# A change to a kernel

A Trainium2 kernel in raw Bass. Each change is traced through the code before it is run; then its result is given, and at the end why.

## The inputs

The reference program's inputs, by name, type and shape:

~~~text
x: float32 [3125, 128]
src: int32 [100000]
dst: int32 [100000]
edge_attr_64: float32 [100000, 64]
edge_type_16: int32 [100000]
L0_gnn_We1: float32 [320, 32]
L0_gnn_be1: float32 [32]
L0_gnn_We2: float32 [32, 128]
L0_gnn_be2: float32 [128]
L0_gnn_Wn1: float32 [256, 64]
L0_gnn_bn1: float32 [64]
L0_gnn_Wn2: float32 [64, 128]
L0_gnn_bn2: float32 [128]
L1_gnn_W: float32 [128, 128]
L1_gnn_a_src: float32 [4, 32]
L1_gnn_a_tgt: float32 [4, 32]
L2_gnn_W: float32 [128, 128]
L2_gnn_a_left: float32 [16, 8]
L2_gnn_a_right: float32 [16, 8]
L2_gnn_bias: float32 [128]
L3_gnn_bases: float32 [8, 128, 128]
L3_gnn_coefficients: float32 [16, 8]
L3_gnn_w_self: float32 [128, 128]
~~~

## The kernel

This version passes the check below. Parts that the changes do not touch are left out, as marked.

~~~python
from contextlib import ExitStack
import concourse.bass as bass
from concourse import mybir
ALU = mybir.AluOpType
ACT = mybir.ActivationFunctionType
AX = mybir.AxisListType
F32 = mybir.dt.float32
I32 = mybir.dt.int32
BF16 = mybir.dt.bfloat16
F16 = mybir.dt.float16
P = 128
N_NODES = 3125
N_BINS = -(-N_NODES // P)
# ... lines 14 to 16 left out
D = 128
N_EDGES = 100000
SORT_P = 125
SORT_J = N_EDGES // SORT_P
TILES = 4
BLOCK = TILES * P
N_BLOCKS = (N_EDGES + N_BINS * (BLOCK - 1)) // BLOCK
UNROLL = 10
N_BLOCKS = -(-N_BLOCKS // UNROLL) * UNROLL
N_POS = N_BLOCKS * BLOCK
EDGE_D = 64
# ... lines 28 to 33 stand in the diff
WORDS = 1024
CHUNK = 4
DUMMIES = CHUNK - 1
CHUNKS = (SORT_J + N_BINS * DUMMIES) // CHUNK
N_TILES = N_BLOCKS * TILES
TILE_ROWS = -(-N_TILES // P)
N_SLOT_ROWS = TILE_ROWS * P * (P // CHUNK)
KEY_BIT, INDEX_BIT, FLAG = 18, 2, 1
def pipeline(eng, stages):
    deepest = max(lag for lag, _ in stages)
    head = -(-(deepest + UNROLL) // UNROLL) * UNROLL
    def step(k):
        for lag, fn in stages:
            if 0 <= k - lag < N_BLOCKS:
                fn(k - lag, (k - lag) // UNROLL, (k - lag) % UNROLL)
    for k in range(head):
        step(k)
    with eng.Fori(head // UNROLL, N_BLOCKS // UNROLL) as i:
        for c in range(UNROLL):
            for lag, fn in stages:
                at = c - lag
                fn(i * UNROLL + at, i + at // UNROLL, at % UNROLL)
    for k in range(N_BLOCKS, N_BLOCKS + deepest):
        step(k)
class Shared:
    pass
class Chain:
    def __init__(self, eng, sem):
        self.eng, self.sem, self.n = eng, sem, 0
    def do(self, ins):
        self.n += 1
        ins.then_inc(self.sem, 1)
        self.eng.wait_ge(self.sem, self.n)
class Core:
# ... lines 68 to 76 left out
    def sb(self, name, shape, dt=F32):
        return self.ctx.enter_context(self.nc.sbuf_tensor(f"{self.tag}_{name}", shape, dt))
    def ps(self, name, shape=(P, 512)):
        return self.ctx.enter_context(self.nc.psum_tensor(f"{self.tag}_ps_{name}", list(shape), F32))
    def sem(self, name):
        self.taken.append(self.nc.alloc_semaphore(name=f"{self.tag}_s_{name}"))
        return self.taken[-1]
    def sems(self, name, n):
        return [self.sem(f"{name}{i}") for i in range(n)]
    def block(self):
        return self.ctx.enter_context(self.nc.Block())
def constants(nc, g):
    with Core(nc, "con") as c:
        s_c = c.sem("c")
        block = c.block()
        @block.gpsimd
        def _(gp):
            ch = Chain(gp, s_c)
            ch.do(gp.memset(g.ident[:], 0.0))
            ch.do(gp.affine_select(out=g.ident[:], in_=g.ident[:], compare_op=ALU.not_equal, fill=1.0,
                                   base=0, pattern=[[-1, P]], channel_multiplier=1))
            ch.do(gp.memset(g.ones[:], 1.0))
            ch.do(gp.affine_select(out=g.earlier[:], in_=g.ones[:], compare_op=ALU.is_gt, fill=0.0,
                                   base=0, pattern=[[1, P]], channel_multiplier=-1))
            ch.do(gp.iota(g.iota[:], pattern=[[1, P]], base=1, channel_multiplier=0,
# ... lines 102 to 115 stand in the diff
        (g.w1[:], args["W1"]), (g.w2[:], args["W2"]),
        (g.a1[:, 0, :], args["a_src"].rearrange("h f -> (h f)").partition_broadcast(P)),
        (g.a1[:, 1, :], args["a_tgt"].rearrange("h f -> (h f)").partition_broadcast(P)),
        (g.a2[:, 0, :], args["a_left"].rearrange("c h -> (c h)").partition_broadcast(P)),
        (g.a2[:, 1, :], args["a_right"].rearrange("c h -> (c h)").partition_broadcast(P)),
# ... lines 121 to 137 left out
def block_tables(v, ch, g, sort, turn, bins_i, bins_f, starts):
# ... lines 139 to 147 left out
    v.sem_inc(s_row, 1)
# ... lines 149 to 216 left out
def chunk_places(v, ch, g, sort, words, turn):
    s_row, s_col, s_past, s_tab = turn
    per_tile = P // CHUNK
    total, before = sort.p_total[:, 0:N_BINS], sort.p_before[0:SORT_P, 0:N_BINS]
# ... lines 221 to 226 left out
    v.sem_inc(s_row, 1)
# ... lines 228 to 246 left out
    v.sem_inc(s_past, 1)
    v.wait_ge(s_tab, 1)
    for n, (at, to) in enumerate(TILE_HALVES):
        ch.do(v.tensor_single_scalar(g.bin_s[:, at:to], sort.p_pos[n][0:1, 0:to - at], float(N_BINS - 1), ALU.min))
def tile_products(pe, g, sort, turn):
    s_row, s_col, s_past, s_tab = turn
    pe.wait_ge(s_row, 1)
    pe.transpose(sort.p_total[0:N_BINS, P:2 * P], sort.upto[:], g.ident[:]).then_inc(s_col, 1)
    pe.wait_ge(s_past, 1)
    for n, (at, to) in enumerate(TILE_HALVES):
        mm = pe.matmul(sort.p_pos[n][:, 0:to - at], g.ones[0:N_BINS, :], sort.past_tiles[:, at:to],
                       start=True, stop=True)
# ... lines 259 to 265 stand in the diff
            v.wait_ge(s_pos, a - PICKS + 1)
        v.scalar_tensor_tensor(sort.pick[:, a % PICKS, :], sort.rank[:, a, :], sort.base[0:SORT_P, a:a + 1],
                               sort.in_bin[:, a, :], ALU.add, ALU.mult).then_inc(s_pick, 1)
    v.wait_ge(s_pos, N_BINS)
    for n, half in enumerate(HALVES):
        ch.do(v.tensor_copy(pos_i[:, half], sort.p_pos[n][0:SORT_P, 0:SORT_J // 2]))
def sum_bins(pe, g, sort, s_pick, s_pos):
    for a in range(N_BINS):
        pe.wait_ge(s_pick, a + 1)
        for n, half in enumerate(HALVES):
            mm = pe.matmul(sort.p_pos[n][0:SORT_P, 0:SORT_J // 2], g.ident[0:SORT_P, 0:SORT_P],
                           sort.pick[:, a % PICKS, half], start=(a == 0), stop=(a == N_BINS - 1))
        mm.then_inc(s_pos, 1)
def as_blocks(rec_dram):
    return rec_dram.rearrange("(k p t) w -> p k (t w)", p=P, t=TILES)
def slot_tiles(rec_s_dram):
    return rec_s_dram[0:N_SLOT_ROWS, :].rearrange("(c q s) w -> q c (s w)", q=P, s=P // CHUNK)
def order_edges(nc, g, args, edges_dram, rec_d_dram):
    with Core(nc, "ord") as c:
# ... lines 285 to 289 left out
        sort.bin_f, sort.hot = c.sb("bin_f", [SORT_P, SORT_J], BF16), c.sb("hot", [SORT_P, SORT_J])
        sort.in_bin = c.sb("in_bin", [SORT_P, N_BINS, SORT_J], BF16)
        sort.p_pos = [c.ps(f"pos{n}") for n in range(2)]
        pos_i = c.sb("pos_i", [SORT_P, SORT_J], I32)
        ranks = c.sb("rank", [P, N_BINS, SORT_J], F16)
        sort.rank = ranks[0:SORT_P]
# ... lines 296 to 301 stand in the diff
        sort.counts = c.sb("counts", [SORT_P, N_BINS + 1])
        sort.blocks_i = c.sb("blocks_i", [P, N_BINS], I32)
        sort.blocks, sort.upto, sort.base, sort.step = (
            c.sb(n, [P, N_BINS]) for n in ("blocks", "upto", "base", "step"))
        sort.past, sort.none = c.sb("past", [N_BINS, 2, N_BLOCKS]), c.sb("none", [P, N_BLOCKS])
        sort.cols = c.sb("cols", [N_BINS, 2])
        bins_f = c.sb("bins_f", [P, N_BLOCKS])
        down = c.sb("down", [SORT_P, 1])
        recs = c.sb("recs", [SORT_P, SORT_J, DW], I32)
        dst_f, id_f = (recs[:, :, w].bitcast(F32) for w in (1, 3))
        sort.chunks, sort.lack, sort.bins_left = (c.sb(n, [SORT_P, N_BINS]) for n in ("chunks", "lack", "bins_left"))
        sort.chunks_i = c.sb("chunks_i", [SORT_P, N_BINS], I32)
        sort.dummy, sort.dummy_i = c.sb("dummy", [SORT_P, N_BINS, DUMMIES]), c.sb("dummy_i", [SORT_P, N_BINS, DUMMIES], I32)
        sort.off = c.sb("off", [P, N_BINS + 1])
        sort.key_i, sort.key = c.sb("key_i", [P, CHUNKS], I32), c.sb("key", [P, CHUNKS])
        bases, coef = c.sb("bases", [D, N_BASES, D]), c.sb("coef", [P, N_REL * N_BASES])
# ... lines 318 to 326 stand in the diff
        @block.sync
        def _(sp):
            loads = weight_loads(g, args)
            for tile, key in ((dst_i, "dst"), (src_i, "src"), (type_i, "type")):
                sp.dma_start(tile[:], args[key].rearrange(by_edge, p=SORT_P)).then_inc(s_in, 16)
# ... lines 332 to 335 left out
            sp.dma_start(bases[:], args["bases"].rearrange("b i o -> i b o")).then_inc(s_w, 16)
            sp.dma_start(coef[:], args["coefficients"].rearrange("r b -> (r b)").partition_broadcast(P)
                         ).then_inc(s_w, 16)
            for tile, array in loads:
                sp.dma_start(tile, array).then_inc(s_node, 16)
            sp.dma_start(g.X[0:LAST, FULL, :], args["x"][FULL * P:N_NODES, :]).then_inc(s_node, 16)
            sp.wait_ge(s_recs, 1)
            sp.dma_start(edges_dram.rearrange("(p j) w -> p (j w)", p=SORT_P),
                         recs[:].rearrange("p j w -> p (j w)")).then_inc(s_out, 16)
            sp.wait_ge(s_emp, 3)
            sp.dma_start(slot_tiles(g.rec_s_dram), g.slots[:]).then_inc(s_em, 16)
            sp.dma_start(as_blocks(rec_d_dram), g.rec_d[:].rearrange("p (k t) w -> p k (t w)", t=TILES)
                         ).then_inc(s_em, 16)
            sp.wait_ge(s_out, 16)
            sp.wait_ge(s_em, 32)
            sp.wait_ge(s_node, 16 * (len(loads) + 1))
            sp.wait_ge(s_flag, 1)
# ... lines 353 to 362 stand in the diff
            ch.do(v.tensor_copy(next_f[:], next_i[:]))
            ch.do(v.tensor_copy(recs[:, :, 0], src_i[:]))
            ch.do(v.tensor_copy(dst_f, dst_i[:]))
            v.wait_ge(s_id, 1)
            ch.do(v.tensor_copy(id_f, pos_i[:]))
            ch.do(v.tensor_copy(recs[:, :, 2], pos_i[:]))
            v.sem_inc(s_recs, 1)
            ch.do(v.tensor_tensor(sort.hot[:, 0:SORT_J - 1], dst_f[:, 0:SORT_J - 1], dst_f[:, 1:SORT_J], ALU.is_gt))
            ch.do(v.tensor_tensor(sort.hot[:, SORT_J - 1:SORT_J], dst_f[:, SORT_J - 1:SORT_J], next_f[:], ALU.is_gt))
            ch.do(v.tensor_reduce(down[:], sort.hot[:], AX.X, ALU.max))
            bin_numbers(v, ch, sort, dst_i)
            bin_counts(v, ch, sort)
            ch.do(v.tensor_copy(sort.counts[:, N_BINS:N_BINS + 1], down[:]))
            v.sem_inc(s_cnt, 1)
# ... lines 377 to 382 stand in the diff
            v.sem_inc(s_flag, 1)
            unsorted = v.value_load(g.unsorted[0:1, 0:1], min_val=0, max_val=1)
            with v.If(unsorted > 0):
                s_u = Chain(v, s_vu)
                bin_ranks(v, s_u, sort)
                positions(v, s_u, sort, pos_i, s_upick, s_upos)
# ... lines 389 to 394 stand in the diff
            ch.do(v.tensor_scalar(sort.bins_left[:], g.iota_blocks[0:SORT_P, 0:N_BINS], -1.0, float(N_BINS),
                                  ALU.mult, ALU.add))
            pack_words(v, ch, sort, src_i, dst_i, type_i, words)
            bin_numbers(v, ch, sort, src_i)
            bin_counts(v, ch, sort)
            pad_words(v, ch, g, sort, words)
            v.sem_inc(s_cnt, 1)
# ... lines 402 to 422 left out
        def _(gp):
            gp.iota(pos_i[:], pattern=[[1, SORT_J]], base=0,
                    channel_multiplier=SORT_J).then_inc(s_id, 1)
            gp.memset(g.slots[:], FLAG).then_inc(s_emp, 1)
            gp.memset(g.rec_d[:], 0).then_inc(s_emp, 1)
            gp.wait_ge(s_emp, 2)
            gp.memset(g.rec_d[:, :, 1:2].bitcast(F32), float(-2 * N_ROWS)).then_inc(s_emp, 1)
# ... lines 430 to 433 left out
            for r in range(0, N_REL, 4):
                wall = g.wall[:, r:r + 4, :]
# ... lines 436 to 442 left out
            unsorted = gp.value_load(g.unsorted[0:1, 0:1], min_val=0, max_val=1)
            with gp.If(unsorted > 0):
                gp.wait_ge(s_done, 1)
                gp.wait_ge(s_em, 32)
# ... lines 447 to 453 stand in the diff
def chunk(g, j):
    return g.words[:].rearrange("p (c w) -> p c w", w=CHUNK)[:, j, :]
def scatter_by_source(gp, g, phase, s_sc):
    for j in range(*SCATTER[phase]):
        gp.indirect_dma_start(g.rec_s_dram, bass.IndirectOffsetOnAxis(g.pos_s[:, j:j + 1], axis=0),
                              chunk(g, j), None).then_inc(s_sc, 16)
def scattered(sp, phase, s_sc):
    first, end = SCATTER[phase]
    if end > first:
        sp.wait_ge(s_sc, 16 * (end - first))
def layer_norm(v, ch, g, s_var, s_std):
    full = [P, N_BINS, D]
# ... lines 466 to 471 left out
    v.sem_inc(s_var, 1)
# ... lines 473 to 476 left out
def node_phase(nc, g, layer, tables):
    with Core(nc, f"n{layer}") as c:
# ... lines 479 to 482 left out
        s_var, s_std, s_h, s_v = c.sem("var"), c.sem("std"), c.sem("h"), c.sem("v")
        s_t, s_tc, s_w, s_wc, s_m, s_mc, s_tab = (c.sem(n) for n in ("t", "tc", "w", "wc", "m", "mc", "tab"))
        s_row, s_ma, s_sc = (c.sem(n) for n in "row ma sc".split())
# ... lines 486 to 488 left out
        if layer in (1, 2):
# ... lines 490 to 610 left out
        def _(sp):
            if layer == 3:
                rows = tables.rearrange("(a n r) f -> a n (r f)", a=N_BINS, n=P)
# ... lines 614 to 625 left out
def rec_f(rec, k):
    return rec[:, bass.ds(k * TILES, TILES), 1:2].bitcast(F32).broadcast_to([P, TILES, P])
def slot_fields(v, ch, g, s_in, s_dec, s_turn, s_out, banks):
    shape = [P, TILE_ROWS, P]
    row_i, loc_i, flag_i = (g.TMP[:, n * TILE_ROWS:(n + 1) * TILE_ROWS, :].bitcast(I32) for n in range(3))
    row, loc, flag = (g.H[:, n * TILE_ROWS:(n + 1) * TILE_ROWS, :] for n in range(3))
# ... lines 632 to 639 left out
    v.sem_inc(s_dec, 1)
    for n, (at, to) in enumerate(SLOT_PARTS):
        v.wait_ge(s_turn, n + 1)
        v.tensor_copy(g.row_s[:, at * P:to * P], banks[n][:, 0:(to - at) * P]).then_inc(s_out, 1)
    for n, (at, to) in enumerate(SLOT_PARTS):
        v.wait_ge(s_turn, n + 3)
        v.tensor_single_scalar(g.loc_s[:, at * P:to * P], banks[n][:, 0:(to - at) * P], 1.0, ALU.add).then_inc(s_out, 1)
    v.wait_ge(s_out, 4)
SLOT_PARTS = ((0, 4), (4, TILE_ROWS))
def turn_fields(pe, g, s_dec, s_turn, s_out, banks):
    pe.wait_ge(s_dec, 1)
    for field in range(2):
        for n, (at, to) in enumerate(SLOT_PARTS):
            if field:
                pe.wait_ge(s_out, n + 1)
            for c in range(at, to):
                mm = pe.transpose(banks[n][:, (c - at) * P:(c - at + 1) * P], g.H[:, field * TILE_ROWS + c, :],
                                  g.ident[:])
            mm.then_inc(s_turn, 1)
def ge(eng, sem, value):
    if isinstance(value, int) and value <= 0:
        return
    eng.wait_ge(sem, value)
def tick(eng, sem):
    eng.sem_inc(sem, 1)
def gather_stages(act, gp, rec, words, index, rows, tables, s_ix, s_g, s_tick, s_free):
    per = 16 * TILES * len(rows)
    def lay(k, q, b):
        ge(act, s_g[b], q * per)
        for n, w in enumerate(words):
            ins = act.copy(index[b][:, n, :], rec[:, bass.ds(k * TILES, TILES), w])
        ins.then_inc(s_ix, 1)
    def gather(k, q, b):
        ge(gp, s_free, k - (UNROLL - 1))
        gp.wait_ge(s_ix, k + 1)
        tick(gp, s_tick)
        for n in range(len(rows)):
            for t in range(TILES):
# ... lines 678 to 714 stand in the diff
                    for t in range(TILES):
# ... lines 716 to 727 stand in the diff
            def records_to(k):
# ... lines 729 to 833 stand in the diff
                v.wait_ge(s_r[b], 16 * (q + 1))
                v.tensor_scalar(own[b % 2][:], edge, g.first[:, bass.ds(k, 1)], None, ALU.is_ge).then_inc(s_own, 1)
# ... lines 836 to 856 stand in the diff
def add_sum(v, g, bin_of, p_sum, width, ring, s_sum, s_acc, s_tick):
    def fn(k, q, b):
        bank = p_sum if ring == 1 else p_sum[b % ring]
        v.wait_ge(s_sum, k + 1)
        ge(v, s_acc, k)
        a = bin_register(v, bin_of, k, s_tick)
        there = g.acc[:, bass.ds(a, 1), 0:width]
        v.tensor_tensor(there, there, bank[:, 0:width].unsqueeze(1), ALU.add).then_inc(s_acc, 1)
    return fn
def finish(nc, g, layer, out=None):
    with Core(nc, f"f{layer}") as c:
        s_v, s_sum, s_o = c.sem("v"), c.sem("sum"), c.sem("o")
        block = c.block()
        @block.vector
        def _(v):
            ch = Chain(v, s_v)
            if layer in (1, 2):
                heads = 4 if layer == 1 else 8
                f = D // heads
                acc = g.acc[:, :, 0:heads * (f + 1)].rearrange("p a (h f) -> p a h f", h=heads)
# ... lines 877 to 880 left out
                for a in range(N_BINS):
                    ins = v.tensor_tensor(tmp[:, a], acc[:, a, :, 0:f],
                                          den[:, a, :].unsqueeze(2).broadcast_to([P, heads, f]), ALU.mult)
                ch.do(ins)
                if layer == 2:
                    ch.do(v.tensor_tensor(g.TMP[:], g.TMP[:],
# ... lines 887 to 892 stand in the diff
            @block.sync
            def _(sp):
                sp.wait_ge(s_sum, 1)
                sp.dma_start(out[0:FULL * P, :].rearrange("(a b) f -> b a f", b=P), g.X[:, 0:FULL, :]).then_inc(s_o, 16)
                sp.dma_start(out[FULL * P:N_NODES, :], g.X[0:LAST, FULL, :]).then_inc(s_o, 16)
# ... lines 898 to 902 left out
def relation_sum(nc, g):
    with Core(nc, "rel") as c:
        hot = [c.sb(f"hot{b}", [P, TILES, P]) for b in range(UNROLL)]
        index = [c.sb(f"index{b}", [P, 1, TILES], I32) for b in range(UNROLL)]
        row = [c.sb(f"row{b}", [P, TILES, D]) for b in range(UNROLL)]
        p_sum = [c.ps(f"sum{b}") for b in range(2)]
        s_g, s_tick = c.sems("g", UNROLL), c.sem("tick")
        s_ix, s_init, s_hot, s_sum, s_part, s_acc = (c.sem(n) for n in "ix init hot sum part acc".split())
        block = c.block()
        io = (g.row_s[:].unsqueeze(2), (0,), index, (row,), (g.tab3,), s_ix, s_g, s_tick, s_sum)
        @block.gpsimd
        def _(gp):
            gp.memset(g.acc[:, :, 0:D], 0.0).then_inc(s_init, 1)
# ... lines 916 to 920 left out
        def _(pe):
            def mm_sum(k, q, b):
                ge(pe, s_acc, k - 1)
                pe.wait_ge(s_hot, k + 1)
                pe.wait_ge(s_g[b], 16 * TILES * (q + 1))
                for t in range(TILES):
                    mm = pe.matmul(p_sum[b % 2][:, t * D:(t + 1) * D], hot[b][:, t, :], row[b][:, t, :],
                                   start=True, stop=True)
                mm.then_inc(s_sum, 1)
            pipeline(pe, [(0, mm_sum)])
        @block.vector
        def _(v):
            v.wait_ge(s_init, 1)
            def make_hot(k, q, b):
# ... lines 935 to 952 left out
def segment_max(nc, g, staged):
    HEADS, W = 4, 132
    with Core(nc, "max") as c:
        hot = [c.sb(f"hot{b}", [P, TILES, P]) for b in range(UNROLL)]
        index = [c.sb(f"index{b}", [P, 1, TILES], I32) for b in range(UNROLL)]
        row = [c.sb(f"row{b}", [P, TILES, W]) for b in range(UNROLL)]
# ... lines 959 to 961 left out
        p_hot = [c.ps(f"hot{b}") for b in range(2)]
        p_s = [c.ps(f"s{h}") for h in range(HEADS)]
        s_g, s_st, s_tick = c.sems("g", UNROLL), c.sems("st", UNROLL), c.sem("tick")
        s_ix, s_init, s_hot, s_turn, s_mask, s_all, s_red, s_top = (
            c.sem(n) for n in "ix init hot turn mask all red top".split())
        s_used = c.sem("used")
        block = c.block()
        io = (g.rec_d, (0,), index, (row,), (g.tab1,), s_ix, s_g, s_tick, s_used)
# ... lines 970 to 1035 left out
def target_terms(nc, g):
    H = 4
# ... lines 1038 to 1056 left out
def attention_sum(nc, g, layer, staged):
    heads = 4 if layer == 1 else 8
    f = D // heads
    W = heads * (f + 1)
    T = 2 * heads if layer == 1 else heads
    with Core(nc, f"att{layer}") as c:
        hot = [c.sb(f"hot{b}", [P, TILES, P]) for b in range(UNROLL)]
        index = [c.sb(f"index{b}", [P, 1, TILES], I32) for b in range(UNROLL)]
        row = [c.sb(f"row{b}", [P, TILES, heads, f + 1]) for b in range(UNROLL)]
        hot_t = [c.sb(f"hot_t{b}", [P, BLOCK]) for b in range(2)]
# ... lines 1067 to 1071 left out
        p_hot = [c.ps(f"hot{b}") for b in range(2)]
        p_t = [c.ps(f"t{b}") for b in range(2)]
        p_sum = [c.ps(f"sum{b}") for b in range(2)]
        s_g, s_tick = c.sems("g", UNROLL), c.sem("tick")
# ... lines 1076 to 1079 left out
        s_sc, s_read = c.sem("sc"), c.sem("read")
# ... lines 1081 to 1085 left out
        io = (g.rec_d, (0,), index, (flat,), (g.tab2,), s_ix, s_g, s_tick, s_sum)
# ... lines 1087 to 1156 left out
        def _(v):
# ... lines 1158 to 1160 left out
            def make_hot(k, q, b):
# ... lines 1162 to 1166 left out
            def score(k, q, b):
# ... lines 1168 to 1175 left out
                if layer == 2:
                    v.wait_ge(s_read, k + 1)
                    v.scalar_tensor_tensor(x, x, 0.2, x, ALU.mult, ALU.max).then_inc(s_val, 1)
# ... lines 1179 to 1181 left out
            def scale(k, q, b):
                v.wait_ge(s_neg, k + 1)
                v.tensor_scalar(neg[b][:], neg[b][:], 0.2, -0.2, ALU.mult, ALU.add).then_inc(s_v3, 1)
# ... lines 1185 to 1187 left out
            def less_most(k, q, b):
                v.wait_ge(s_v4, k + 1)
                v.tensor_tensor(val[b][:], val[b][:], most[b][:], ALU.subtract).then_inc(s_val, 1)
# ... lines 1191 to 1203 left out
def graph_layers(nc, args, out):
    g = Shared()
    with ExitStack() as ctx:
        def sb(name, shape, dt=F32):
            return ctx.enter_context(nc.sbuf_tensor(name, shape, dt))
        def dram(name, shape, dt=F32):
            return nc.dram_tensor(name, shape, dt).ap()
        g.ident, g.ones, g.earlier = sb("ident", [P, P]), sb("ones", [P, P]), sb("earlier", [P, P])
        g.iota, g.iota_blocks = sb("iota", [P, P]), sb("iota_blocks", [P, TILE_ROWS * P])
        g.rec_d = sb("rec_d", [P, N_POS // P, DW], I32)
        g.bin_d, g.bin_s = sb("bin_d", [1, N_BLOCKS], I32), sb("bin_s", [1, TILE_ROWS * P], I32)
# ... lines 1215 to 1220 stand in the diff
        g.first, g.shift = sb("first", [P, N_BLOCKS]), sb("shift", [P, N_BLOCKS])
        g.wall = sb("wall", [D, N_REL, D])
        edges_dram = dram("edges_dram", [N_EDGES, DW], I32)
# ... lines 1224 to 1231 stand in the diff
        order_edges(nc, g, args, edges_dram, rec_d_dram)
        g.H, g.TMP = sb("H", [P, N_BINS, D]), sb("TMP", [P, N_BINS, D])
# ... lines 1234 to 1245 stand in the diff
        target_terms(nc, g)
        attention_sum(nc, g, 1, staged)
        finish(nc, g, 1)
        node_phase(nc, g, 2, g.tab2)
        attention_sum(nc, g, 2, None)
# ... lines 1251 to 1262 left out
def kernel(**inputs):
# ... lines 1264 to 1268 left out
    arrays, args = {}, {}
    for short, name in _INS.items():
        a = _np.ascontiguousarray(inputs[name])
        arrays[f"in_{name}"] = a
        args[short] = nc.dram_tensor(f"in_{name}", a.shape, _mybir.dt.from_np(a.dtype), kind="ExternalInput").ap()
# ... lines 1274 to 1277 left out
~~~

## The check

Each version is built for the chip and then run in the instruction-level simulator with its race detector on. The run must end, and the outputs must be finite and agree with the reference within bounds. A version can fail by a data race, a semaphore race, a deadlock, NaN or inf, wrong values, a read of memory that it has not written, or a refusal by the build. The simulator fills memory that was never written with NaN and refuses most reads of bytes that still belong to an earlier tile.

## Change 1, to the kernel above

~~~diff
--- before.py
+++ after.py
@@ -28,6 +28,7 @@
 N_REL, N_BASES = 16, 8
 HID1, HID2 = 32, 64
 IN_D = EDGE_D + HID1
+PARTS = 3
 EPS = 1e-5
 BIG = 1e30
 DW = 4
@@ -102,14 +103,18 @@
                           allow_small_or_imprecise_dtypes=True))
             ch.do(gp.iota(g.iota_blocks[:], pattern=[[1, TILE_ROWS * P]], base=0, channel_multiplier=0,
                           allow_small_or_imprecise_dtypes=True))
+            ch.do(gp.iota(g.iota_p[:], pattern=[[0, 1]], base=0, channel_multiplier=1,
+                          allow_small_or_imprecise_dtypes=True))
             ch.do(gp.iota(g.trash[:], pattern=[[P, CHUNKS]], base=N_SLOT_ROWS, channel_multiplier=1,
                           allow_small_or_imprecise_dtypes=True))
 def weight_loads(g, args):
     return [
         (g.we1_src[:], args["We1"][0:D, :]), (g.we1_dst[:], args["We1"][D:2 * D, :]),
-        (g.we1_row[0:EDGE_D, :], args["We1"][2 * D:2 * D + EDGE_D, :]), (g.we2[:], args["We2"]),
+        (g.we1_row[0:EDGE_D, :], args["We1"][2 * D:2 * D + EDGE_D, :]),
+        (g.we2[0:HID1, :], args["We2"]), (g.we2[HID2:HID2 + HID1, :], args["We2"]),
         (g.wn1_dst[:], args["Wn1"][0:D, :]), (g.wn1_msg[:], args["Wn1"][D:2 * D, :]),
-        (g.wn2b[0:64, :], args["Wn2"]), (g.wn2b[64:65, :], args["bn2"].unsqueeze(0)),
+        (g.wn2[0:HID2, 0:D], args["Wn2"]), (g.wn2[HID2:P, D:2 * D], args["Wn2"]),
+        (g.bn2[:], args["bn2"].partition_broadcast(P)),
         (g.be2[:], args["be2"].unsqueeze(1)),
         (g.bias0[:, 0:HID2], args["bn1"].partition_broadcast(P)),
         (g.bias0[:, HID2:IN_D], args["be1"].partition_broadcast(P)),
@@ -259,7 +264,7 @@
     mm.then_inc(s_tab, 1)
 TILE_HALVES = [(n * TILE_ROWS * P // 2, (n + 1) * TILE_ROWS * P // 2) for n in range(2)]
 HALVES = [slice(n * SORT_J // 2, (n + 1) * SORT_J // 2) for n in range(2)]
-PICKS = 4
+PICKS = 2
 def positions(v, ch, sort, pos_i, s_pick, s_pos):
     for a in range(N_BINS):
         if a >= PICKS:
@@ -296,6 +301,7 @@
         sort.part = ranks[:].rearrange("p a j -> p (a j)")[:, 0:2 * (N_BINS + 1) * CHUNKS].bitcast(F32).rearrange(
             "p (a c) -> p a c", c=CHUNKS)
         words = ranks[:, N_BINS - 3:N_BINS, :].rearrange("p a j -> p (a j)")[:, 0:2 * WORDS].bitcast(I32)
+        dst_slots = ranks[:, 0:3, :].rearrange("p a j -> p (a j)")[:, 0:2 * N_TILES].bitcast(I32)
         sort.past_tiles = ranks[0:N_BINS, N_BINS - 6:N_BINS - 3, :].rearrange("p a j -> p (a j)")[
             :, 0:2 * TILE_ROWS * P].bitcast(F32)
         sort.pick = c.sb("pick", [SORT_P, PICKS, SORT_J])
@@ -318,9 +324,9 @@
         part = c.sb("part", [D, 4, D])
         sort.p_before, sort.p_total, sort.p_tab = c.ps("before"), c.ps("total"), c.ps("tab")
         s_in, s_z, s_v, s_cnt, s_mm, s_flag, s_recs, s_out, s_emp, s_em, s_done, s_sc, s_id, s_vu, s_w, s_wall, \
-            s_upick, s_upos, s_node = (
+            s_upick, s_upos, s_node, s_back, s_dst = (
                 c.sem(n) for n in
-                "in z v cnt mm flag recs out emp em done sc id vu w wall upick upos node".split())
+                "in z v cnt mm flag recs out emp em done sc id vu w wall upick upos node back dst".split())
         turns = [c.sems(f"turn{n}", 4) for n in range(2)]
         block = c.block()
         by_edge = "(p j) -> p j"
@@ -353,10 +359,17 @@
             unsorted = sp.value_load(g.unsorted[0:1, 0:1], min_val=0, max_val=1)
             with sp.If(unsorted > 0):
                 sp.wait_ge(s_sc, 16 * SORT_J)
+                sp.dma_start(g.rec_d[:].rearrange("p (k t) w -> p k (t w)", t=TILES), as_blocks(rec_d_dram)
+                             ).then_inc(s_back, 16)
+                sp.wait_ge(s_dst, 1)
+                sp.dma_start(g.dst_d_dram.rearrange("(k p t) -> p k t", p=P, t=TILES),
+                             dst_slots.rearrange("p (k t) -> p k t", t=TILES)).then_inc(s_back, 16)
+                sp.wait_ge(s_back, 32)
         @block.vector
         def _(v):
             ch = Chain(v, s_v)
             v.memset(next_i[:], N_NODES).then_inc(s_z, 1)
+            v.memset(g.wn2[:], 0.0)
             v.memset(g.X[:, FULL, :], 0.0).then_inc(s_z, 1)
             v.tensor_copy(g.we1_row[EDGE_D:IN_D, :], g.ident[EDGE_D:IN_D, EDGE_D:IN_D]).then_inc(s_z, 1)
             v.wait_ge(s_in, 64)
@@ -377,6 +390,7 @@
             v.wait_ge(s_mm, 2)
             block_tables(v, ch, g, sort, turns[0], g.bin_d, bins_f, g.first)
             ch.do(v.tensor_scalar(g.shift[:], bins_f[:], float(-P), 1.0, ALU.mult, ALU.add))
+            ch.do(v.tensor_scalar(g.node[:], bins_f[:], float(P), g.iota_p[:], ALU.mult, ALU.add))
             ch.do(v.tensor_single_scalar(sort.none[:], g.first[:], float(N_EDGES - BLOCK), ALU.min))
             ch.do(v.tensor_copy(g.start[:], sort.none[0:1, :]))
             ch.do(v.tensor_single_scalar(g.unsorted[:], sort.p_total[0:1, N_BINS:N_BINS + 1], 1.0, ALU.min))
@@ -389,6 +403,8 @@
                 v.wait_ge(s_out, 16)
                 s_u.do(v.memset(recs[:, :, 3:4].bitcast(F32), float(2 * N_POS)))
                 v.sem_inc(s_done, 1)
+                v.wait_ge(s_back, 16)
+                v.tensor_copy(dst_slots, g.rec_d[:, :, 1].bitcast(F32)).then_inc(s_dst, 1)
             v.memset(words[:].bitcast(F32), 2.0 ** -23)
             v.memset(sort.off[:, 0:N_BINS], 0.0)
             v.memset(sort.off[:, N_BINS:N_BINS + 1], float(2 * N_SLOT_ROWS))
@@ -447,7 +463,7 @@
                 for j in range(SORT_J):
                     gp.indirect_dma_start(rec_d_dram, bass.IndirectOffsetOnAxis(pos_i[:, j:j + 1], axis=0),
                                           recs[:, j, :], None).then_inc(s_sc, 16)
-SHARES = {"n0": 44, "mlp": N_BLOCKS // 2, "n1": 40, "att1": 0, "n2": 0, "n3": 0}
+SHARES = {"n0": 44, "mlp": 0, "n1": 40, "att1": 0, "n2": 0, "n3": 0}
 SHARES["att1"] = CHUNKS - sum(SHARES.values())
 ENDS = [sum(list(SHARES.values())[:n]) for n in range(len(SHARES) + 1)]
 SCATTER = {phase: (ENDS[n], ENDS[n + 1]) for n, phase in enumerate(SHARES)}
@@ -678,37 +694,37 @@
                 gp.indirect_dma_start(rows[n][b][:, t, :], None, tables[n],
                                       bass.IndirectOffsetOnAxis(index[b][:, n, t:t + 1], axis=0)).then_inc(s_g[b], 16)
     return lay, gather
-def edge_mlp(nc, g, edge_attr, edges_dram, rec_d_dram):
+def edge_mlp(nc, g, args, edge_attr, edges_dram, rec_d_dram):
+    HALF = BLOCK // 2
     with Core(nc, "mlp") as c:
-        hot = [c.sb(f"hot{b}", [P, TILES, P]) for b in range(UNROLL)]
+        hot = [c.sb(f"hot{b}", [P, TILES, P]) for b in range(RING)]
         index = [c.sb(f"index{b}", [P, 2, TILES], I32) for b in range(UNROLL)]
         row = [c.sb(f"row{b}", [P, TILES, IN_D]) for b in range(UNROLL)]
-        hot_t = [c.sb(f"hot_t{b}", [P, BLOCK]) for b in range(2)]
+        aim = [c.sb(f"aim{b}", [P, BLOCK], I32) for b in range(UNROLL)]
+        hot_t = [c.sb(f"hot_t{b}", [P, BLOCK], BF16) for b in range(RING)]
+        dst = [c.sb(f"dst{b}", [P, PARTS, IN_D], BF16) for b in range(RING)]
         row_t = [c.sb(f"row_t{b}", [IN_D, BLOCK]) for b in range(2)]
-        dst = [c.sb(f"dst{b}", [P, IN_D]) for b in range(UNROLL)]
-        h1 = [c.sb(f"h1{b}", [32, BLOCK]) for b in range(2)]
+        h1 = [c.sb(f"h1{b}", [IN_D, HALF]) for b in range(2)]
         em = [c.sb(f"em{b}", [P, BLOCK]) for b in range(2)]
-        h2 = [c.sb(f"h2{b}", [EDGE_D + 1, BLOCK]) for b in range(2)]
-        nm = [c.sb(f"nm{b}", [P, TILES, D]) for b in range(2)]
-        p_hot, p_row, p_em, p_nm, p_sum = (c.ps(n) for n in "hot row em nm sum".split())
-        p_h = [c.ps(f"h{b}") for b in range(2)]
+        h2 = [c.sb(f"h2{b}", [P, HALF]) for b in range(2)]
+        nm = [c.sb(f"nm{b}", [P, TILES, D + 1]) for b in range(2)]
+        less = c.sb("less", [P, D])
+        own = [c.sb(f"own{b}", [P, TILES]) for b in range(2)]
+        p_row, p_h1, p_nm, p_sum = (c.ps(n) for n in "row h1 nm sum".split())
+        p_h2 = [c.ps(f"h2{b}") for b in range(2)]
+        p_em = c.ps("em", (P, 2 * BLOCK))[:].rearrange("p (h f) -> p h f", h=2)[:, :, 0:HALF]
         s_g, s_tick = c.sems("g", UNROLL), c.sem("tick")
-        (s_ix, s_init, s_hot, s_turn, s_turned, s_dst, s_h1, s_h1r, s_em, s_emr, s_h2, s_h2r, s_nm, s_nmr,
-         s_sum, s_acc) = (c.sem(n) for n in "ix init hot turn turned dst h1 h1r em emr h2 h2r nm nmr sum acc".split())
-        s_e, s_r = c.sems("e", UNROLL), c.sems("r", UNROLL)
-        own = [c.sb(f"own{b}", [P, TILES]) for b in range(2)]
-        s_own, s_loc, s_sc = c.sem("own"), c.sem("loc"), c.sems("sc", UNROLL)
-        place = [c.sb(f"place{b}", [P, 1], I32) for b in range(UNROLL)]
-        moved = [c.sb(f"moved{b}", [P, CHUNK], I32) for b in range(UNROLL)]
+        (s_ix, s_init, s_hot, s_turn, s_turned, s_dst, s_part, s_h1, s_h1r, s_em, s_emr, s_h2, s_h2r, s_nm, s_nmr,
+         s_sum, s_acc) = (c.sem(n) for n in
+                          "ix init hot turn turned dst part h1 h1r em emr h2 h2r nm nmr sum acc".split())
+        s_e, s_r, s_aim = c.sems("e", UNROLL), c.sems("r", UNROLL), c.sems("aim", UNROLL)
+        s_own, s_loc, s_hot_t, s_take, s_split = (c.sem(n) for n in "own loc hot_t take split".split())
         block = c.block()
         src_rows = [r[:, :, EDGE_D:IN_D] for r in row]
         io = (g.rec_d, (0, 2), index, (src_rows,), (g.tab0,), s_ix, s_g, s_tick, s_turn)
         @block.gpsimd
         def _(gp):
-            for b in range(2):
-                gp.memset(h2[b][EDGE_D:EDGE_D + 1, :], 1.0).then_inc(s_init, 1)
-                gp.wait_ge(s_init, b + 1)
-            gp.memset(g.acc[:, :, 0:D], 0.0).then_inc(s_init, 1)
+            gp.memset(g.acc[:], 0.0).then_inc(s_init, 1)
             unsorted = gp.value_load(g.unsorted[0:1, 0:1], min_val=0, max_val=1)
             def gather_edges(k, q, b):
                 with gp.If(unsorted > 0):
@@ -716,12 +732,7 @@
                         gp.indirect_dma_start(row[b][:, t, 0:EDGE_D], None, edge_attr,
                                               bass.IndirectOffsetOnAxis(index[b][:, 1, t:t + 1], axis=0)
                                               ).then_inc(s_e[b], 16)
-            def scatter(k, q, b):
-                if b % 2:
-                    return
-                gp.indirect_dma_start(g.rec_s_dram, bass.IndirectOffsetOnAxis(place[b][:], axis=0),
-                                      moved[b][:], None).then_inc(s_sc[b], 16)
-            pipeline(gp, [(0, gather_stages(None, gp, *io)[1]), (0, gather_edges), (0, scatter)])
+            pipeline(gp, [(0, gather_stages(None, gp, *io)[1]), (0, gather_edges)])
         @block.sync
         def _(sp):
             unsorted = sp.value_load(g.unsorted[0:1, 0:1], min_val=0, max_val=1)
@@ -729,105 +740,131 @@
                 return g.rec_d[:, bass.ds(k * TILES, TILES), :].rearrange("p t w -> p (t w)")
             def load_run(k, q, b):
                 ge(sp, s_turn, k - (UNROLL - 1))
+                ge(sp, s_hot_t, k - (UNROLL - 1))
                 tick(sp, s_tick)
                 start = sp.value_load(g.start[0:1, bass.ds(k, 1)], min_val=0, max_val=N_EDGES - BLOCK)
                 sp.dma_start(records_to(k), edges_dram[bass.ds(start, BLOCK), :].rearrange("(p t) w -> p (t w)", p=P)
                              ).then_inc(s_r[b], 16)
+                sp.dma_start(aim[b][:], args["dst"][bass.ds(start, BLOCK)].partition_broadcast(P)
+                             ).then_inc(s_aim[b], 16)
                 sp.dma_start(row[b][:, :, 0:EDGE_D],
                              edge_attr[bass.ds(start, BLOCK), :].rearrange("(p t) f -> p t f", p=P)
                              ).then_inc(s_e[b], 16 * TILES)
             def load_sorted(k, q, b):
                 ge(sp, s_turn, k - (UNROLL - 1))
+                ge(sp, s_hot_t, k - (UNROLL - 1))
                 tick(sp, s_tick)
                 sp.dma_start(records_to(k), rec_d_dram[bass.ds(k * BLOCK, BLOCK), :].rearrange(
                     "(p t) w -> p (t w)", p=P)).then_inc(s_r[b], 16)
+                sp.dma_start(aim[b][:], g.dst_d_dram[bass.ds(k * BLOCK, BLOCK)].partition_broadcast(P)
+                             ).then_inc(s_aim[b], 16)
             with sp.If(unsorted < 1):
                 pipeline(sp, [(0, load_run)])
             with sp.If(unsorted > 0):
                 pipeline(sp, [(0, load_sorted)])
-            for b in range(0, UNROLL, 2):
-                sp.wait_ge(s_sc[b], 16 * (N_BLOCKS // UNROLL))
+            tick(sp, s_tick)
         @block.scalar
         def _(act):
             lay = gather_stages(act, None, *io)[0]
             def lay_both(k, q, b):
                 ge(act, s_e[b], 16 * TILES * q)
                 act.wait_ge(s_r[b], 16 * (q + 1))
-                if b % 2 == 0:
-                    j = q * (UNROLL // 2) + b // 2 + SCATTER["mlp"][0]
-                    ge(act, s_sc[b], 16 * q)
-                    act.copy(place[b][:], g.pos_s[:, bass.ds(j, 1)])
-                    act.copy(moved[b][:].bitcast(F32), g.words[:, bass.ds(j * CHUNK, CHUNK)].bitcast(F32))
                 lay(k, q, b)
             def turned(k, q, b):
                 act.wait_ge(s_turn, k + 1)
                 ge(act, s_h1, k - 1)
-                act.copy(hot_t[b % 2][:], p_hot[:])
                 act.copy(row_t[b % 2][:], p_row[0:IN_D, :]).then_inc(s_turned, 1)
             def h1_relu(k, q, b):
                 act.wait_ge(s_h1, k + 1)
                 ge(act, s_em, k - 1)
-                act.activation(h1[b % 2][:], p_h[b % 2][HID2:HID2 + HID1, :], ACT.Relu).then_inc(s_h1r, 1)
+                act.activation(h1[b % 2][:], p_h1[0:IN_D, 0:HALF], ACT.Relu).then_inc(s_h1r, 1)
             def em_relu(k, q, b):
                 act.wait_ge(s_em, k + 1)
                 ge(act, s_h2, k - 1)
-                act.activation(em[b % 2][:], p_em[:], ACT.Relu, bias=g.be2[:]).then_inc(s_emr, 1)
+                act.activation(em[b % 2][:].rearrange("p (h f) -> p h f", h=2), p_em, ACT.Relu,
+                               bias=g.be2[:]).then_inc(s_emr, 1)
             def h2_relu(k, q, b):
                 act.wait_ge(s_h2, k + 1)
                 ge(act, s_nm, k - 1)
-                act.activation(h2[b % 2][0:HID2, :], p_h[b % 2][0:HID2, :], ACT.Relu).then_inc(s_h2r, 1)
+                act.activation(h2[b % 2][:], p_h2[b % 2][:, 0:HALF], ACT.Relu).then_inc(s_h2r, 1)
             pipeline(act, [(0, lay_both), (3, turned), (5, h2_relu), (4, h1_relu), (4, em_relu)])
         @block.tensor
         def _(pe):
-            pe.wait_ge(s_init, 3)
+            pe.wait_ge(s_init, 2)
             def turn(k, q, b):
                 ge(pe, s_turned, k)
-                pe.wait_ge(s_hot, k + 1)
-                for t in range(TILES):
-                    pe.transpose(p_hot[:, t * P:(t + 1) * P], hot[b][:, t, :], g.ident[:])
                 pe.wait_ge(s_e[b], 16 * TILES * (q + 1))
                 pe.wait_ge(s_g[b], 16 * TILES * (q + 1))
                 tick(pe, s_tick)
                 for t in range(TILES):
                     mm = pe.transpose(p_row[0:IN_D, t * P:(t + 1) * P], row[b][:, t, :], g.ident[:])
                 mm.then_inc(s_turn, 1)
-            def mm_h1(k, q, b):
+            def sides(b):
+                edges = (slice(0, HALF), slice(HALF, BLOCK))
+                return [(n, edges[n], p_h1[n * HID2:n * HID2 + HID1, 0:HALF],
+                         p_h2[b % 2][n * HID2:(n + 1) * HID2, 0:HALF]) for n in range(2)]
+            def mm_part(k, q, b):
                 ge(pe, s_h2r, k - 1)
-                pe.wait_ge(s_turned, k + 1)
+                ge(pe, s_h1r, k)
+                pe.wait_ge(s_hot_t, k + 1)
                 pe.wait_ge(s_dst, k + 1)
                 tick(pe, s_tick)
-                pe.matmul(p_h[b % 2][0:IN_D, :], dst[b][:], hot_t[b % 2][:], start=True, stop=False)
-                pe.matmul(p_h[b % 2][HID2:HID2 + HID1, :], g.we1_row[:], row_t[b % 2][:],
-                          start=False, stop=True).then_inc(s_h1, 1)
+                for part in range(PARTS):
+                    for n, edges, to_h1, to_h2 in sides(b):
+                        pe.matmul(to_h2, dst[b % RING][:, part, 0:HID2], hot_t[b % RING][:, edges],
+                                  start=(part == 0), stop=False)
+                    for n, edges, to_h1, to_h2 in sides(b):
+                        mm = pe.matmul(to_h1, dst[b % RING][:, part, HID2:IN_D], hot_t[b % RING][:, edges],
+                                       start=(part == 0), stop=False)
+                mm.then_inc(s_part, 1)
+            def mm_h1(k, q, b):
+                pe.wait_ge(s_turned, k + 1)
+                tick(pe, s_tick)
+                for n, edges, to_h1, to_h2 in sides(b):
+                    mm = pe.matmul(to_h1, g.we1_row[:], row_t[b % 2][:, edges], start=False, stop=True)
+                mm.then_inc(s_h1, 1)
             def mm_em(k, q, b):
                 ge(pe, s_emr, k)
                 pe.wait_ge(s_h1r, k + 1)
                 tick(pe, s_tick)
-                pe.matmul(p_em[:], g.we2[:], h1[b % 2][:], start=True, stop=True).then_inc(s_em, 1)
+                for n in range(2):
+                    rows = slice(n * HID2, n * HID2 + HID1)
+                    mm = pe.matmul(p_em[:, n, :], g.we2[rows, :], h1[b % 2][rows, :],
+                                   start=True, stop=True)
+                mm.then_inc(s_em, 1)
             def mm_h2(k, q, b):
                 pe.wait_ge(s_emr, k + 1)
                 tick(pe, s_tick)
-                pe.matmul(p_h[b % 2][0:HID2, :], g.wn1_msg[:], em[b % 2][:],
-                          start=False, stop=True).then_inc(s_h2, 1)
+                for n, edges, to_h1, to_h2 in sides(b):
+                    mm = pe.matmul(to_h2, g.wn1_msg[:], em[b % 2][:, edges], start=False, stop=True)
+                mm.then_inc(s_h2, 1)
             def mm_nm(k, q, b):
                 ge(pe, s_nmr, k)
                 pe.wait_ge(s_h2r, k + 1)
                 tick(pe, s_tick)
-                for t in range(TILES):
-                    mm = pe.matmul(p_nm[:, t * P:(t + 1) * P], h2[b % 2][:, t * P:(t + 1) * P], g.wn2b[:],
+                for t in range(2):
+                    mm = pe.matmul(p_nm[:, t * 2 * D:(t + 1) * 2 * D], h2[b % 2][:, t * P:(t + 1) * P], g.wn2[:],
                                    start=True, stop=True)
                 mm.then_inc(s_nm, 1)
             def mm_sum(k, q, b):
                 ge(pe, s_acc, k)
+                pe.wait_ge(s_hot, k + 1)
                 pe.wait_ge(s_nmr, k + 1)
                 for t in range(TILES):
-                    mm = pe.matmul(p_sum[:, 0:D], hot[b][:, t, :], nm[b % 2][:, t, :],
+                    mm = pe.matmul(p_sum[:, 0:D + 1], hot[b % RING][:, t, :], nm[b % 2][:, t, :],
                                    start=(t == 0), stop=(t == TILES - 1))
                 mm.then_inc(s_sum, 1)
-            pipeline(pe, [(1, turn), (3, mm_h2), (2, mm_h1), (4, mm_sum), (2, mm_em), (3, mm_nm)])
+            pipeline(pe, [(2, mm_part), (1, turn), (3, mm_h2), (2, mm_h1), (4, mm_sum), (2, mm_em), (3, mm_nm)])
         @block.vector
         def _(v):
-            v.wait_ge(s_init, 3)
+            ch = Chain(v, s_split)
+            v.memset(p_h1[:], 0.0)
+            for b in range(2):
+                v.memset(nm[b][:, :, D:D + 1], 1.0)
+            ch.do(v.tensor_single_scalar(less[:], g.bn2[:], -1.0, ALU.mult))
+            split(v, ch, g.dst0, [g.dst_parts[:, :, n, :] for n in range(PARTS)])
+            v.sem_inc(s_init, 1)
+            v.wait_ge(s_init, 2)
             def localize(k, q, b):
                 words = g.rec_d[:, bass.ds(k * TILES, TILES), :]
                 target, edge = words[:, :, 1].bitcast(F32), words[:, :, 3].bitcast(F32)
@@ -836,21 +873,38 @@
                 v.wait_ge(s_own, k + 1)
                 v.scalar_tensor_tensor(target, target, g.shift[:, bass.ds(k, 1)], own[b % 2][:],
                                        ALU.add, ALU.mult).then_inc(s_loc, 1)
+            def make_hot_t(k, q, b):
+                v.wait_ge(s_aim[b], 16 * (q + 1))
+                ge(v, s_part, k - (RING - 1))
+                v.tensor_scalar(hot_t[b % RING][:].rearrange("n (t p) -> n t p", p=P),
+                                aim[b][:].rearrange("n (p t) -> n t p", p=P), g.node[:, bass.ds(k, 1)], None,
+                                ALU.is_equal).then_inc(s_hot_t, 1)
             def make_hot(k, q, b):
                 v.wait_ge(s_loc, k + 1)
-                ge(v, s_sum, k - (UNROLL - 1))
-                v.tensor_tensor(hot[b][:], g.iota[:].unsqueeze(1).broadcast_to([P, TILES, P]), rec_f(g.rec_d, k),
-                                ALU.is_equal).then_inc(s_hot, 1)
+                ge(v, s_sum, k - (RING - 1))
+                v.tensor_tensor(hot[b % RING][:], g.iota[:].unsqueeze(1).broadcast_to([P, TILES, P]),
+                                rec_f(g.rec_d, k), ALU.is_equal).then_inc(s_hot, 1)
             def bring_dst(k, q, b):
-                ge(v, s_h1, k - (UNROLL - 1))
+                ge(v, s_part, k - (RING - 1))
                 a = bin_register(v, g.bin_d, k, s_tick)
-                v.tensor_copy(dst[b][:].unsqueeze(1), g.dst0[:, bass.ds(a, 1), :]).then_inc(s_dst, 1)
+                v.tensor_copy(dst[b % RING][:].rearrange("p n f -> p (n f)").unsqueeze(1),
+                              g.dst_parts[:, bass.ds(a, 1), :, :].rearrange("p a n f -> p a (n f)")
+                              ).then_inc(s_dst, 1)
             def nm_relu(k, q, b):
                 v.wait_ge(s_nm, k + 1)
                 ge(v, s_sum, k - 1)
-                v.tensor_scalar_max(nm[b % 2][:].rearrange("p t f -> p (t f)"), p_nm[:], 0.0).then_inc(s_nmr, 1)
-            pipeline(v, [(0, localize), (0, make_hot), (0, bring_dst), (4, nm_relu),
-                         (5, add_sum(v, g, g.bin_d, p_sum, D, 1, s_sum, s_acc, s_tick))])
+                v.tensor_tensor(nm[b % 2][:, :, 0:D].rearrange("p (h t) f -> p h t f", h=2),
+                                p_nm[:].rearrange("p (t h f) -> p h t f", h=2, f=D),
+                                less[:].unsqueeze(1).unsqueeze(1).broadcast_to([P, 2, TILES // 2, D]),
+                                ALU.max).then_inc(s_nmr, 1)
+            pipeline(v, [(0, localize), (0, make_hot_t), (0, bring_dst), (4, nm_relu), (2, make_hot),
+                         (5, add_sum(v, g, g.bin_d, p_sum, D + 1, 1, s_sum, s_acc, s_tick))])
+RING = 5
+def split(v, ch, whole, parts):
+    for n, part in enumerate(parts):
+        ch.do(v.tensor_copy(part, whole))
+        if n < PARTS - 1:
+            ch.do(v.tensor_tensor(whole, whole, part, ALU.subtract))
 def bin_register(v, bin_of, k, s_tick):
     tick(v, s_tick)
     return v.value_load(bin_of[0:1, bass.ds(k, 1)], min_val=0, max_val=N_BINS - 1)
@@ -887,6 +941,11 @@
                                           g.bias2[:].unsqueeze(1).broadcast_to([P, N_BINS, D]), ALU.add))
                 ch.do(v.tensor_tensor(g.X[:], g.X[:], g.TMP[:], ALU.add))
             else:
+                if layer == 0:
+                    full = [P, N_BINS, D]
+                    ch.do(v.tensor_tensor(g.TMP[:], g.acc[:, :, D:D + 1].broadcast_to(full),
+                                          g.bn2[:].unsqueeze(1).broadcast_to(full), ALU.mult))
+                    ch.do(v.tensor_tensor(g.X[:], g.X[:], g.TMP[:], ALU.add))
                 ch.do(v.tensor_tensor(g.X[:], g.X[:], g.acc[:, :, 0:D], ALU.add))
             v.sem_inc(s_sum, 1)
         if out is not None:
@@ -1215,6 +1274,8 @@
         rec_d_dram = dram("rec_d_dram", [N_POS, DW], I32)
         g.rec_s_dram = dram("rec_s_dram", [N_SLOT_ROWS + CHUNKS * P, CHUNK], I32)
         g.words, g.pos_s, g.trash = sb("words", [P, WORDS], I32), sb("pos_s", [P, CHUNKS], I32), sb("trash", [P, CHUNKS])
+        g.iota_p, g.node = sb("iota_p", [P, 1]), sb("node", [P, N_BLOCKS])
+        g.dst_d_dram = dram("dst_d_dram", [N_POS], I32)
         g.slots = sb("slots", [P, TILE_ROWS, P], I32)
         g.row_s, g.loc_s = sb("row_s", [P, TILE_ROWS * P], I32), sb("loc_s", [P, TILE_ROWS * P])
         g.start, g.unsorted = sb("start", [1, N_BLOCKS], I32), sb("unsorted", [1, 1], I32)
@@ -1224,8 +1285,8 @@
         g.X = sb("X", [P, N_BINS, D])
         g.we1_src, g.we1_dst = sb("we1_src", [D, HID1]), sb("we1_dst", [D, HID1])
         g.we1_row = sb("we1_row", [IN_D, HID1])
-        g.we2, g.wn1_dst, g.wn1_msg = sb("we2", [32, D]), sb("wn1_dst", [D, 64]), sb("wn1_msg", [D, 64])
-        g.wn2b, g.be2, g.bias0 = sb("wn2b", [65, D]), sb("be2", [P, 1]), sb("bias0", [P, 96])
+        g.we2, g.wn1_dst, g.wn1_msg = sb("we2", [IN_D, D]), sb("wn1_dst", [D, 64]), sb("wn1_msg", [D, 64])
+        g.wn2, g.bn2, g.be2, g.bias0 = sb("wn2", [P, 2 * D]), sb("bn2", [P, D]), sb("be2", [P, 1]), sb("bias0", [P, 96])
         g.w1, g.w2, g.w_self = sb("w1", [D, D]), sb("w2", [D, D]), sb("w_self", [D, D])
         g.a1, g.a2, g.bias2 = sb("a1", [P, 2, D]), sb("a2", [P, 2, D]), sb("bias2", [P, D])
         constants(nc, g)
@@ -1234,12 +1295,13 @@
         g.mu, g.var, g.std = (sb(n, [P, N_BINS]) for n in ("mu", "var", "std"))
         g.acc = sb("acc", [P, N_BINS, 136])
         g.den, g.tgt, g.top = sb("den", [P, N_BINS, 8]), sb("tgt", [P, N_BINS, 8]), sb("top", [P, N_BINS, 4])
-        g.dst0 = sb("dst0", [P, N_BINS, 96])
+        g.dst0 = g.TMP[:, :, 0:IN_D]
+        g.dst_parts = sb("dst_parts", [P, N_BINS, PARTS, IN_D], BF16)
         g.tab0, g.tab1, g.tab2 = dram("tab0", [N_ROWS, 32]), dram("tab1", [N_ROWS, 132]), dram("tab2", [N_ROWS, 136])
         g.tab3 = dram("tab3", [N_ROWS * N_REL, D])
         staged = dram("staged", [N_BLOCKS, P, TILES * 132])
         node_phase(nc, g, 0, g.tab0)
-        edge_mlp(nc, g, args["edge_attr"], edges_dram, rec_d_dram)
+        edge_mlp(nc, g, args, args["edge_attr"], edges_dram, rec_d_dram)
         finish(nc, g, 0)
         node_phase(nc, g, 1, g.tab1)
         segment_max(nc, g, staged)
~~~

### Trace

1. Hunks in order.
 - Constants: `PARTS = 3`; `g.iota_p` [P,1] by iota.
 - Loads: `We2` twice into `g.we2` rows 0:32 and 64:96, `Wn2` into two diagonal blocks of `g.wn2` [128,256], `g.bn2` broadcast.
 - `PICKS` goes from 4 to 2.
 - `order_edges`: alias `dst_slots` in `ranks[:, 0:3]`; semaphores `s_back`, `s_dst`; a reload of `rec_d` and a store to `dst_d_dram` under `unsorted > 0`; `v.memset(g.wn2[:])`; `g.node`.
 - `SHARES["mlp"] = 0`.
 - `edge_mlp`: rings of 5, `aim`, BF16 `hot_t` and `dst`, two half-blocks side by side, eight PSUM banks, new stage `mm_part`, counts in column D.
 - `finish` adds count × `bn2`; allocations change; `g.dst0` becomes `g.TMP[:, :, 0:IN_D]`.

2. Sizes: N_BINS 25, N_BLOCKS 220, N_TILES 880, TILE_ROWS 7, CHUNKS 218. `dst_slots` needs 1760 of 2400 F16 elements, so it fits. The shares become 44, 0, 40 and 134; `SCATTER["mlp"]` is (44,44), so the removed mlp scatter owes nothing and its `s_sc` waits leave with it. The att1 scatter call is left out.

3. Does the `Wn2` load overtake the zeroing? `v.memset(g.wn2[:], 0.0)` has no increment, but the next Vector instruction, the memset of `g.X`, raises `s_z` to 2. The later SP load into `g.X[0:LAST, FULL, :]` needs that value too, and the only place for its wait is lines 332 to 335, before all weight loads. The Trainium skill page on PSUM calls the Vector queue strict FIFO. That wait line itself is left out. `sp.wait_ge(s_node, 16 * (len(loads) + 1))` follows the longer list.

4. `g.node` = bin·128 + p; `iota_p` is written in `constants`, an earlier block. `g.shift` = 1 − 128·bin shows the bin is zero-based, so `aim == node` means the edge's destination is node p of the bin.

5. Unsorted branch. Vector raises `s_done`, then waits `s_back` 16. GpSimd waits `s_done` and scatters; SP waits `s_sc` 16·800, reloads, raises `s_back`; Vector copies and raises `s_dst`; SP stores. The second DMA on `s_back` follows `s_dst`, so the wait for 16 has one meaning. No cycle is visible.
 Can anything overwrite `dst_slots` during the store? `sort.part` also starts at the head of `ranks` and spans 11336 elements, and Vector has no wait for `s_back` 32 afterwards. A write to `sort.part` after the branch would be unordered against that DMA. Its writer is left out, and the branch runs only for unsorted destinations. This stays open as a possible race.

6. PSUM count: `row`, `h1`, `nm`, `sum` take 4, `h20` and `h21` take 2, `em` at (P, 1024) fp32 takes 2: eight banks exactly. `mm_em` uses row tiles 0 and 64; the skill's PSUM page forbids different row tiles in one bank at once. `p_em[:, 0, :]` and `p_em[:, 1, :]` lie 512 fp32 apart, so in different banks. `to_h1` at partitions 0 and 64, and `to_h2` at 0:64 and 64:128, are different quadrants, so `start=True` of one side does not clear the other's bits.

7. Is unwritten PSUM read? `h1_relu` reads `p_h1[0:IN_D, 0:HALF]`, while matmuls write rows 0:32 and 64:96. Rows 32:64 come from `v.memset(p_h1[:], 0.0)`, before `v.sem_inc(s_init, 1)`. That bare increment follows `ch.do` waits on later Vector instructions, so it cannot fire early. GpSimd gives the other increment, and PE and Vector wait for 2, the total. Rows 32:64 of `we2` are unwritten and never read.

8. PSUM reuse. `p_h1`: `ge(pe, s_h1r, k)` means block k−1 is read out. `p_h2[b % 2]`: `ge(pe, s_h2r, k - 1)` means k−2 is read. `p_em`, `p_nm`, `p_sum` and `p_row` are held by `s_emr`, `s_nmr`, `s_acc` and `s_turned` at k. `mm_h1` and `mm_h2` continue groups opened earlier on the same in-order engine; the p_h2 groups of neighbouring blocks use different banks.

9. SBUF rings. `hot_t[b % 5]` and `dst[b % 5]`: block 5 waits `s_part` ≥ 1, so `mm_part(0)` is done; 5 divides 10, so slots follow k. `hot`: block 5 waits `s_sum` ≥ 1. `aim[b]`: block 10 waits `s_hot_t` ≥ 1. `row[b]` likewise through `s_turn`. `s_aim[b]` gets 16 per lap and is waited at 16(q+1).

10. Deadlock? Take PE step 10. `mm_part(8)` needs `h1_relu(7)`, at ACT step 11 after `turned(8)` and `h2_relu(6)`; their producers `turn(8)`, `mm_h2(6)` and `mm_h1(7)` stand in PE step 9. `turn(9)` needs `turned(8)`, in hand. `mm_h2(7)` needs `em_relu(7)`, whose `mm_em(7)` is in PE step 9. `mm_h1(8)` needs `turned(8)`. `mm_sum(6)` needs `make_hot(6)` at Vector step 8, `nm_relu(6)` at step 10 after `mm_nm(6)` of PE step 9, and `add_sum(5)`, later in Vector step 10 after `mm_sum(5)` of PE step 9. `mm_em(8)` needs `h1_relu(8)` at ACT step 12, after `turned(9)` and `h2_relu(7)`, whose PE parts precede it in step 10. `mm_nm(7)` needs `h2_relu(7)`. At Vector step 0, `make_hot_t` and `bring_dst` have no positive `s_part` wait. At step 219 `make_hot_t` needs `mm_part(214)`, PE step 216, which needs nothing newer from Vector. The tail steps drain in the same order.

11. Index order. Transposed columns are t·128+p. `aim` holds edges at p·4+t, and `"n (p t) -> n t p"` written into `"n (t p) -> n t p"` matches. Half 0 is tiles 0 and 1, half 1 tiles 2 and 3. `mm_nm` for t puts tile t in the first 128 columns and 2+t in the next; `"p (t h f) -> p h t f"` into `"p (h t) f -> p h t f"` restores tile 2h+t.

12. Values. `max(x, -b) + b` equals relu(x+b). Column D of `nm` is 1.0, so `acc[:, :, D]` counts owned edges and `finish` adds count·`bn2`. GpSimd now clears all of `g.acc`, column D included. `hot_t` is not masked by `own`, but `hot` is, so foreign edges drop out of the sum. The three BF16 parts recover an fp32 value, and BF16 meets BF16 in `mm_part`.

13. Operand legality. `nm_relu` has one PSUM input and three free dims; the skill gives `tensor_tensor` three 3-D patterns, with the partition count held apart from the dims. `we2[64:96]` and `h1[64:96]` start on the same partition. The moving width is at most 512.

14. `g.dst0` in `TMP`: is it live when `TMP` is reused? `split` reads it in `edge_mlp`, and `finish` writes `TMP` one core later. Layer 0's own use of `TMP` is left out, so no fault can be claimed.

15. Space in `edge_mlp`: visible globals are about 128.6 KB and its tiles about 71.4 KB, near 200.0 KB against about 208 KiB. `order_edges` gives back 6400 bytes through `PICKS = 2`, more than the globals grow by then.

16. Weighing: the sorted path closes everywhere printed. The riskiest new access is the PE opening a new `p_h1` group while ACT reads the single bank, closed by `ge(pe, s_h1r, k)`. What remains is the unsorted-only overlap of `dst_slots` with `sort.part`, whose writer is unseen, and layer 0's unseen use of `TMP`. The forecast is a pass.

Verdict before the run: it passes the check (chance of passing: 73 in 100).

### Result

The version passed the check.

## Why change 1 passed

A near version failed with a data race:

~~~text
PsumBankConflict: PSUM bank conflict (core 0): Activation READ(mlp_ps_mid) and the earlier PE WRITE(mlp_ps_mid) both use PSUM bank 6, partitions 0-31, and nothing orders them: the earlier instruction is PE instruction #160 and engine Activation is only synchronized with PE instructions through #157.
Prior Instruction I-6075 :  PE Matmult out=[dt.float32@mlp_ps_mid_set+384:[[1024, 128], [1, 128]]] in=[dt.float32@wn2_set:[[128, 64], [1, 128]], dt.float32@mlp_h20_set+128:[[256, 64], [1, 128]]] start_tensor_calc=True stop_tensor_calc=True tile_size=(64, 128) tile_position=(0, 0) 
[cut]
~~~

From that version to this one (the hunks that bear on the fault; 6 others are left out):

~~~diff
--- before.py
+++ after.py
@@ -710,8 +711,7 @@
         less = c.sb("less", [P, D])
         own = [c.sb(f"own{b}", [P, TILES]) for b in range(2)]
-        p_row, p_h1, p_sum = c.ps("row"), c.ps("h1"), [c.ps(f"sum{b}") for b in range(2)]
+        p_row, p_h1, p_nm, p_sum = (c.ps(n) for n in "row h1 nm sum".split())
         p_h2 = [c.ps(f"h2{b}") for b in range(2)]
-        p_mid = c.ps("mid", (P, 2 * BLOCK))
-        p_em, p_nm = (p_mid[:].rearrange("p (h s f) -> p h s f", h=2, s=2)[:, :, s, :] for s in range(2))
+        p_em = c.ps("em", (P, 2 * BLOCK))[:].rearrange("p (h f) -> p h f", h=2)[:, :, 0:HALF]
         s_g, s_tick = c.sems("g", UNROLL), c.sem("tick")
         (s_ix, s_init, s_hot, s_turn, s_turned, s_dst, s_part, s_h1, s_h1r, s_em, s_emr, s_h2, s_h2r, s_nm, s_nmr,
@@ -843,15 +844,13 @@
                 tick(pe, s_tick)
                 for t in range(2):
-                    for n in range(2):
-                        rows = slice(n * HID2, (n + 1) * HID2)
-                        mm = pe.matmul(p_nm[:, n, t * P:(t + 1) * P],
-                                       h2[b % 2][rows, t * P:(t + 1) * P], g.wn2[rows, :], start=True, stop=True)
+                    mm = pe.matmul(p_nm[:, t * 2 * D:(t + 1) * 2 * D], h2[b % 2][:, t * P:(t + 1) * P], g.wn2[:],
+                                   start=True, stop=True)
                 mm.then_inc(s_nm, 1)
             def mm_sum(k, q, b):
-                ge(pe, s_acc, k - 1)
+                ge(pe, s_acc, k)
                 pe.wait_ge(s_hot, k + 1)
                 pe.wait_ge(s_nmr, k + 1)
                 for t in range(TILES):
-                    mm = pe.matmul(p_sum[b % 2][:, 0:D + 1], hot[b % RING][:, t, :], nm[b % 2][:, t, :],
+                    mm = pe.matmul(p_sum[:, 0:D + 1], hot[b % RING][:, t, :], nm[b % 2][:, t, :],
                                    start=(t == 0), stop=(t == TILES - 1))
                 mm.then_inc(s_sum, 1)
~~~

The easiest place to break is ACT reading `p_em` while the PE goes on to `mm_nm`. `em_relu` waits `act.wait_ge(s_em, k + 1)` and `ge(act, s_h2, k - 1)`, which points to older PE work. On the PE, `mm_em(k)` is followed in the same step by `mm_nm(k - 1)`, so nothing orders that write against the read. What keeps it right is the allocation: `p_nm` has its own bank, and `p_em` has two that only `mm_em` writes, after `ge(pe, s_emr, k)`.

The near version put both in `p_mid = c.ps("mid", (P, 2 * BLOCK))`, so each bank held 256 columns of em and 256 of nm. Its message fits: a write at `mlp_ps_mid_set+384` is `p_nm`, n=0, t=1. If #157 is the last `mm_em` matmul, then #160 is the third `mm_nm` matmul, that same one. The reader is likely `em_relu`, ACT's reader of `p_mid`.

The deciding rule is in the message and the Trainium skill's PSUM page: different engines must not touch one bank and quadrant unordered, even at different columns.

A single bank for nm could not take two row tiles at once, so the near version's pair of 64-row matmuls became one 128-row matmul over block-diagonal `g.wn2`, zeroed by `v.memset(g.wn2[:], 0.0)`. Taking `p_sum` down to one bank, with `ge(pe, s_acc, k)`, keeps the total at eight.

On a chip. No chip run of this version is shown, and a pass in the simulator leaves that open.

The trace in hindsight. The forecast was right. Steps 6 and 8 decided it: eight banks, em and nm apart, each reuse held by its reader's semaphore. Step 16's choice of `p_h1` missed the em/nm neighbourhood; `mm_em(k - 1)`, one PE step earlier, already waits for `s_h1r` to reach k, so `ge(pe, s_h1r, k)` adds no order in this pipeline.

Step 3 rested on a left-out wait, step 14 on layer 0's unseen use of `TMP`, and step 5 on the unseen writer of `sort.part`. The pass settles the first two for the runs made. Step 5's possible race is in this version's printed lines as far as they go; whether the unsorted branch was executed is not shown, so it stays open.

To carry over. When PSUM tiles of a software pipeline are packed or separated, list for each bank and quadrant every engine's accesses and check that each pair from different engines is ordered, even where the columns differ. A reader that waits only for its own producer does not hold off a later PE write to the same bank.
